# A change to a kernel

A Trainium2 kernel in raw Bass. Each change is traced through the code before it is run; then its result is given, and at the end why.

## The inputs

From the reference program:

~~~python
kernel_name = 'mk_decoder_postln_d1_seqx_r8_d43e91'
~~~

The reference program's inputs, by name, type and shape:

~~~text
x: float32 [8, 128, 256]
ctx_2048: float32 [8, 128, 256]
L0_attn_W: float32 [512, 256]
L0_attn_b: float32 [512]
L0_xattn_time_decay: float32 [256]
L0_xattn_time_first: float32 [256]
L0_ffn_W_up: float32 [1024, 256]
L0_ffn_b_up: float32 [1024]
L0_ffn_W_down: float32 [128, 1024]
L0_ffn_b_down: float32 [128]
L0_ffn_W_q: float32 [1024, 128]
L0_ffn_keys: float32 [8, 45, 2, 64]
L0_ffn_down_embed: float32 [2048, 128]
L0_ffn_up_embed: float32 [2048, 256]
~~~

## The kernel

This version passes the check below. Parts that the changes do not touch are left out, as marked.

~~~python
from contextlib import ExitStack
import concourse.bass as bass
from concourse import mybir
F32 = mybir.dt.float32
BF16 = mybir.dt.bfloat16
I32 = mybir.dt.int32
U32 = mybir.dt.uint32
ALU = mybir.AluOpType
ACT = mybir.ActivationFunctionType
AX_X = mybir.AxisListType.X
P = 128
def decoder_kernel(nc, xT_in, ctxT_in, attn_WT, attn_b, time_decay, time_first, W_upT, b_up, W_downT, b_down,
                   W_q, keys_T, down_embed_T, up_embed, out, a_scratch):
    D, TOK = xT_in.shape
    T = out.shape[1]
    KC = D // P
    PAR = 2
    GT = PAR * T
    GROUPS = TOK // GT
    SEQ = KC * PAR
    CROSS = W_upT.shape[1]
    CC = CROSS // P
    QC = W_q.shape[0] // P
    HH, DK, PH, NK = keys_T.shape
    HEADS = QC
    HALVES = 2
    K8 = 8
    SLOTS = HEADS * K8
# ... lines 29 to 32 left out
    NQ = 4
# ... lines 34 to 39 left out
    assert 2 * SLOTS == P and PAR * NB * BANKP == 512 and D == 256
    with ExitStack() as ctx:
# ... lines 42 to 52 left out
        bup = sb("bup", [P, CC], F32)
        wdn = sb("wdn", [P, CC, P], F32)
        bdn = sb("bdn", [P, 1], F32)
        score_w = sb("score_w", [P, HALVES, HEADS * NK], F32)
# ... lines 57 to 60 left out
        rank_id = sb("rank_id", [P, K8, SLOTS], BF16)
# ... lines 62 to 66 left out
        xT = sb("xT", [P, KC, GT], F32)
        vT = sb("vT", [P, KC, GT], F32)
        gates = sb("gates", [P, SEQ, T], F32)
        y = sb("y", [P, KC, GT], F32)
        sq = sb("sq", [P, KC, GT], F32)
        x1 = sb("x1", [P, KC, GT], F32)
        W = KC * GT
        aa = sb("aa", [P, W + 1], F32)
        x2 = aa[:, 1:W + 1].rearrange("p (k t) -> p k t", k=KC)
        x2keep = sb("x2keep", [P, KC, GT], F32)
        rstd = sb("rstd", [P, GT], F32)
        scr = sb("scr", [P, 2 * CC * GT], F32)
        eb = scr[:, 0:2 * W]
        ea = scr[:, 2 * W:4 * W]
        num = scr[:, 4 * W:5 * W]
        q = scr[:, 5 * W:6 * W]
        kv = scr[:, 6 * W:7 * W]
        uk = scr[:, 7 * W:8 * W]
# ... lines 85 to 88 left out
        bb = sb("bb", [P, W + 1], F32)
        values = bb[:, 1:W + 1]
        h1 = scr[:, 0:CC * GT].rearrange("p (c t) -> p c t", c=CC)
        hT = sb("hT", [P, GT], F32)
        NS = PAR * SLOTS
        sval = sb("sval", [P, PAR, HALVES, HEADS, K8], F32)
        sidx = sb("sidx", [P, PAR, HALVES, HEADS, K8], U32)
        sums = scr[:, 0:PAR * HEADS * K8 * K8].rearrange("p (r h e) -> p r h e", r=PAR, h=HEADS)
        pick = scr[:, 4 * W:6 * W].bitcast(BF16).rearrange("p (x i s) -> p x i s", i=K8, s=SLOTS)
        index = scr[:, 2 * W:4 * W].bitcast(BF16).rearrange("p (x i s) -> p x i s", i=K8, s=SLOTS)
        sc = sb("sc", [P, PAR, HEADS, K8], F32)
        pk = sb("pk", [P, PAR, HEADS, K8], U32)
        rank = sb("rank", [P, PAR, HALVES, SLOTS], BF16)
        pij = scr[:, 0:2 * NS].bitcast(U32).rearrange("p (r x s) -> p r x s", r=PAR, x=HALVES)
        ixy = scr[:, 2 * NS:4 * NS].rearrange("p (r x s) -> p r x s", r=PAR, x=HALVES)
        flat = sb("flat", [P, NS], I32)
        ab_i = sb("ab_i", [P, 2, NS], I32)
        bp = sb("bp", [P, 2, NS], F32)
        a16 = sb("a16", [P, NS], BF16)
        esc = sb("esc", [P, PAR * HEADS, K8], F32)
        esum = sb("esum", [P, PAR * HEADS], F32)
        bT = sb("bT", [P, T], BF16)
# ... lines 111 to 116 left out
        oh_rowT = [oh_rowT_own[:, n] for n in range(2)] + [oh_row[:, n * QP:(n + 1) * QP, :] for n in range(2)]
        oh_col = sb("oh_col", [P, NB, T], BF16)
        Z3 = sb("Z3", [P, 3, NB, GT], BF16)
        neg_ident = sb("neg_ident", [P, P], BF16)
# ... lines 121 to 126 stand in the diff
        w3 = sb("w3", [P, 3, T], BF16)
        wcol = sb("wcol", [P, 2, 3, PAR * NB, QP], BF16)
        stats = sb("stats", [P, PAR, 6], F32)
        mv = sb("mv", [P, PAR, 2], F32)
# ... lines 131 to 135 left out
        bank = [ctx.enter_context(nc.psum_tensor(f"bank{i}", [P, 512], F32)) for i in range(8)]
        ps_pair = (bank[2], bank[1])
        ps_out = (bank[0], bank[1])
        ps_ring = (bank[3], bank[4], bank[6], bank[7])
        ps_gather = (bank[6], bank[7], bank[2], bank[1])
        ps_ln = bank[5]
        ps_turn = bank[0]
        s_x_first = sem("x_of_first_group_loaded")
        s_ctx_first = sem("ctx_of_first_group_loaded")
        s_x = sem("x_loaded")
        s_ctx = sem("ctx_loaded")
# ... lines 147 to 158 left out
        s_gv = sem("gates_values_ready")
# ... lines 160 to 163 left out
        s_y = sem("ln_input_ready")
        s_mean = sem("mean_ready")
        s_cen = sem("centred_ready")
        s_sq = sem("squares_ready")
        s_var = sem("variance_ready")
        s_rstd = sem("rstd_ready")
        s_ln = sem("ln_ready")
# ... lines 171 to 177 left out
        s_aa = sem("value_sums_ready")
        s_num = sem("numerator_step")
# ... lines 180 to 186 left out
        s_simused = sem("sim_used")
# ... lines 188 to 194 left out
        s_ib = [sem(f"rows_broadcast_quarter{n}") for n in range(NQ)]
        s_ohr = sem("onehot_row_ready")
        s_ohrT = [sem(f"onehots_turned_quarter{n}") for n in range(NQ)]
# ... lines 198 to 215 left out
        s_ro = sem("out_rstd_ready")
        s_ob = sem("out_normed")
        s_store = sem("out_stored")
        BASE, DMA_BASE = 1, 16
# ... lines 220 to 234 stand in the diff
            sp.dma_start(wq[:, :, :], W_q.rearrange("(c p) d -> p c d", p=P)).then_inc(s_w_query, 16)
            sp.wait_ge(s_zeros, 3)
            for hh in range(HH):
                sp.dma_start(keys[hh * DK:(hh + 1) * DK, :, hh * NK:(hh + 1) * NK], keys_T[hh]).then_inc(s_w_query, 16)
            sp.dma_start(deT[:, :, :].rearrange("p a b -> p (a b)"), down_embed_T).then_inc(s_w_down_embed, 16)
            sp.dma_start(ue[:, :, :].rearrange("p b d -> p (b d)"),
                         up_embed.rearrange("(a b) d -> a (b d)", b=NB)).then_inc(s_w_up_embed, 16)
            def rows(g):
                sp.wait_ge(s_abp, g + 1)
                sp.dma_start(a_scratch[bass.ds(g, 1), :, :].rearrange("o t s -> t (o s)"), a16[:, :]).then_inc(s_scr, 16)
                sp.wait_ge(s_a, g * NBANK + BASE)
                sp.wait_ge(s_scr, g * 16 + 16)
                for n in range(NQ):
                    pairs = slice(n * QP, (n + 1) * QP)
                    sp.dma_start(oh_row[:, pairs, :].rearrange("p t s -> p (t s)"),
                                 a_scratch[bass.ds(g, 1), pairs, :].rearrange("o t s -> o (t s)").broadcast_to([P, QP * P])
                                 ).then_inc(s_ib[n], 16)
            def turn_rows(g, n):
                if n < 2:
                    sp.wait_ge(s_ohr, g * NQ + n + 1)
                else:
                    sp.wait_ge(s_g, g * NQ + NQ + BASE)
                    sp.wait_ge(s_ohrT[n - 2], g * 16 + 16)
                sp.dma_start_transpose(oh_rowT[n], oh_row[:, n * QP:(n + 1) * QP, :].rearrange("p t s -> p (t s)")
                                       ).then_inc(s_ohrT[n], 16)
            def store(g):
                sp.wait_ge(s_ob, g * PAR + PAR + BASE)
                sp.dma_start(out.rearrange("(g r) t d -> g t r d", r=PAR)[bass.ds(g, 1)].rearrange("o t r d -> (o t) r d"),
                             ob[:, :, :]).then_inc(s_store, 16)
            def one_round(experts, mixers, ahead):
# ... lines 265 to 278 left out
            sp.wait_ge(s_store, 16 * GROUPS + DMA_BASE)
        @block.gpsimd
        def _(pool):
            for s in primed:
                pool.sem_inc(s, BASE)
# ... lines 284 to 298 left out
            nc.gpsimd.memset(keys[:, :, :], 0.0).then_inc(s_zeros, 1)
            nc.gpsimd.iota(rank_id[:, :, :], [[1, K8], [0, SLOTS]], base=0, channel_multiplier=0,
                           allow_small_or_imprecise_dtypes=True)
            nc.gpsimd.iota(row_id[:, :], [[0, 1]], base=0, channel_multiplier=1, allow_small_or_imprecise_dtypes=True)
# ... lines 303 to 313 stand in the diff
                    pool.wait_ge(s_ctx_first, 16)
                else:
                    pool.wait_ge(s_ctx, g * 16)
                nc.gpsimd.tensor_tensor(num, ea[:, W:2 * W], vT[:, :, :].rearrange("p k t -> p (k t)"), ALU.mult)
                pool.wait_ge(s_aa, g + 1)
                nc.gpsimd.tensor_tensor(uk, ea[:, 0:W], aa[:, 0:W], ALU.mult).then_inc(s_num, 1)
                pool.wait_ge(s_num, g * 2 + 1)
                nc.gpsimd.tensor_tensor(num, num, uk, ALU.add).then_inc(s_num, 1)
            def one_round(experts, mixers, ahead):
# ... lines 323 to 334 stand in the diff
        def _(act):
            act.dma_start(ba[:, :], attn_b).then_inc(s_bias, 16)
            act.dma_start(decay[:, :], time_decay).then_inc(s_bias, 16)
            act.dma_start(first[:, :], time_first).then_inc(s_bias, 16)
            act.dma_start(bup[:, :], b_up).then_inc(s_bias, 16)
# ... lines 340 to 344 left out
            def attn(g):
                gate_ps = ps_ln[:, :].rearrange("p (s t) -> p s t", t=T)
                act.wait_ge(s_params, g * 2 + 1)
                for k in range(KC):
                    sl = slice(k * PAR, (k + 1) * PAR)
                    last = nc.scalar.activation(gates[:, sl, 1:T], gate_ps[:, sl, 1:T], ACT.Tanh,
# ... lines 351 to 358 stand in the diff
                                     scale=0.5).then_inc(s_gv, 1)
            def mean(g, n):
                act.wait_ge(s_cen, g * 2 + n + 1)
                nc.scalar.activation(warm[:, 0:1], eps[:, 0:1], ACT.Sqrt)
                nc.scalar.activation(sq[:, :, :], (x1, x2)[n][:, :, :], ACT.Square).then_inc(s_sq, 1)
# ... lines 364 to 370 stand in the diff
                for c in range(KC):
                    last = nc.scalar.activation(uk[:, c * GT:(c + 1) * GT], x1[:, c, :], ACT.Identity,
                                                bias=first[:, c:c + 1])
                last.then_inc(s_uk, 1)
            def wkv1(g):
                act.wait_ge(s_ebx, g + 1)
                nc.scalar.activation(eb, eb, ACT.Exp).then_inc(s_eb, 1)
                act.wait_ge(s_eax, g + 1)
                nc.scalar.activation(ea, ea, ACT.Exp).then_inc(s_ea, 1)
            def keep(g):
                act.wait_ge(s_ln, g * 2 + 2)
                if not first_group(g):
                    act.wait_ge(s_kept_used, g)
                nc.scalar.copy(x2keep[:, :, :], x2[:, :, :]).then_inc(s_keep, 1)
            def up(g, j):
# ... lines 386 to 392 stand in the diff
                    act.wait_ge(s_w_down, 32)
                act.wait_ge(s_down, g + 1)
                nc.scalar.activation(hT[:, :], ps_ln[:, 0:GT], ACT.Identity, bias=bdn[:, 0:1]).then_inc(s_h, 1)
            def score_weights():
                act.wait_ge(s_keyq, 1)
                for hf in range(HALVES):
                    last = nc.scalar.copy(score_w[:, hf, :], ps_pair[hf][:, 0:HEADS * NK])
                last.then_inc(s_score_w, 1)
            def indices(g):
                act.wait_ge(s_simused, g * PAR + PAR)
                for r in range(PAR):
                    for hf in range(HALVES):
                        last = nc.scalar.copy(
                            index[:, r * HALVES + hf].rearrange("p i (h k) -> p i h k", h=HEADS),
                            sidx[:, r, hf].rearrange("p h i -> p i h").unsqueeze(3).broadcast_to([P, K8, HEADS, K8]))
                last.then_inc(s_index, 1)
            def z(g, n, part):
                ready = (s_z, s_zrest[0], s_zrest[1])[part]
                act.wait_ge(ready, g * NBANK + n + 1)
                if n == 0 and part == 0:
                    act.wait_ge(s_g, g * NQ + BASE)
                nc.scalar.copy(Z3[:, part, 2 * n:2 * n + 2, :].rearrange("p b t -> p (b t)"),
                               ps_ring[n % 4][:, :]).then_inc(s_zpart[part], 1)
            def z_step(g, i):
                for part in range(3):
                    if 0 <= i - part < NBANK:
                        z(g, i - part, part)
# ... lines 420 to 422 left out
            def slots(g):
                act.wait_ge(s_abpT, g + 1 + BASE)
                nc.scalar.copy(bT[:, :], ps_ln[:, 0:T])
                nc.scalar.copy(pT[:, :], ps_ln[:, T:2 * T]).then_inc(s_slotT, 1)
            def weigh(g, half_of):
                c = slice(half_of * T // 2, (half_of + 1) * T // 2)
                act.wait_ge(s_m, g * 2 + half_of + 1)
                nc.scalar.activation(wr[:, 0, c], zs[:, c], ACT.Silu).then_inc(s_tw, 1)
            def spread(g, n):
                act.wait_ge(s_a, g * NBANK + n + 1 + BASE)
# ... lines 433 to 441 left out
            def out_stats(g, r):
                if r == PAR - 1:
                    act.wait_ge(s_vo, g * PAR + PAR)
                    nc.scalar.activation(vo[:, :], mv[:, :, 1], ACT.Sqrt, bias=eps[:, 0:1]).then_inc(s_ro, 1)
            def one_round(experts, mixers, ahead):
                mean(mixers, 1)
                var(mixers, 1)
                weigh(experts, 0)
                weigh(experts, 1)
                for n in range(4):
                    up(mixers, n)
                down(mixers)
                if ahead is not None:
                    attn(ahead)
# ... lines 456 to 462 left out
                if ahead is not None:
                    mean(ahead, 0)
                spread(experts, 7)
                turned(experts, 6)
                if ahead is not None:
                    var(ahead, 0)
                turned(experts, 7)
                for i in range(4):
                    z_step(mixers, i)
                choose2(mixers)
                keep(mixers)
                z_step(mixers, 4)
                if ahead is not None:
                    uk_sum(ahead)
                z_step(mixers, 5)
                if ahead is not None:
                    wkv1(ahead)
                for i in range(6, 8):
                    z_step(mixers, i)
                slots(mixers)
                for i in range(8, 10):
                    z_step(mixers, i)
                out_stats(experts, 0)
                out_stats(experts, 1)
            attn(0)
# ... lines 488 to 515 stand in the diff
            weigh(GROUPS - 1, 1)
            spread(GROUPS - 1, 0)
            for n in range(1, NBANK):
                spread(GROUPS - 1, n)
# ... lines 520 to 524 left out
        def _(dve):
# ... lines 526 to 547 left out
            def mean(g, n):
                dve.wait_ge(s_mean, g * 2 + n + 1)
                nc.vector.tensor_tensor((x1, x2)[n][:, :, :], y[:, :, :],
                                        ps_ln[:, 0:GT].unsqueeze(1).broadcast_to([P, KC, GT]),
                                        ALU.subtract).then_inc(s_cen, 1)
            def var(g, n):
                d = (x1, x2)[n]
                dve.wait_ge(s_rstd, g * 2 + n + 1)
                (first_step, mix_step)[n](g, nc.vector.reciprocal(rstd[:, :], rstd[:, :]))
                dve.wait_ge(s_cen, g * 2 + n + 1)
                nc.vector.tensor_tensor(d[:, :, :], d[:, :, :], rstd[:, :].unsqueeze(1).broadcast_to([P, KC, GT]),
                                        ALU.mult).then_inc(s_ln, 1)
            def scan(g):
                if first_group(g):
                    dve.wait_ge(s_neg, 1)
                    nc.vector.tensor_scalar(w_neg[:, :], w_neg[:, :], -1.0, None, ALU.mult).then_inc(s_setup, 1)
                    dve.wait_ge(s_setup, 1)
# ... lines 565 to 571 stand in the diff
                return t.rearrange("p (s t) -> p s t", t=T)
            def wkv1(g):
                dve.wait_ge(s_ln, g * 2 + 1)
                for s in range(SEQ):
                    c = s // PAR
                    last = nc.vector.tensor_tensor_scan(pmax[:, s, :], w_neg[:, c:c + 1].broadcast_to([P, T]),
                                                        k[:, s * T:(s + 1) * T], NEG, ALU.add, ALU.max)
                last.then_inc(s_pmax, 1)
                dve.wait_ge(s_pmax, g + 1)
                nc.vector.tensor_tensor(by_sequence(eb[:, W:2 * W]), by_sequence(k), pmax, ALU.subtract)
                for c in range(KC):
                    sl = slice(c * PAR, (c + 1) * PAR)
                    last = nc.vector.scalar_tensor_tensor(
                        by_sequence(eb[:, c * GT:(c + 1) * GT]), prev_max[:, sl, :], w_neg[:, c:c + 1],
                        pmax[:, sl, :], ALU.add, ALU.subtract)
                last.then_inc(s_ebx, 1)
                dve.wait_ge(s_ebx, g + 1)
                dve.wait_ge(s_uk, g + 1)
                first_step(g, nc.vector.tensor_tensor(by_sequence(q), prev_max, by_sequence(uk), ALU.max))
                nc.vector.tensor_tensor(by_sequence(ea[:, 0:W]), prev_max, by_sequence(q), ALU.subtract)
                nc.vector.tensor_tensor(ea[:, W:2 * W], uk, q, ALU.subtract).then_inc(s_eax, 1)
            def wkv2(g):
                wkv_restart()
                dve.wait_ge(s_eb, g + 1)
                if first_group(g):
                    dve.wait_ge(s_ctx_first, 16)
                else:
                    dve.wait_ge(s_ctx, g * 16)
                wkv_step(g, nc.vector.tensor_tensor(kv, eb[:, W:2 * W], flat2(vT), ALU.mult))
                dve.wait_ge(s_keep, g + BASE)
                nc.vector.tensor_tensor_scan(aa[:, 1:W + 1], eb[:, 0:W], kv, 0.0, ALU.mult, ALU.add).then_inc(s_aa, 1)
                wkv_step(g, nc.vector.tensor_tensor_scan(bb[:, 1:W + 1], eb[:, 0:W], eb[:, W:2 * W], 0.0,
                                                         ALU.mult, ALU.add))
            def wkv3(g):
                dve.wait_ge(s_ea, g + 1)
                wkv_step(g, nc.vector.tensor_tensor(den, ea[:, 0:W], bb[:, 0:W], ALU.mult))
                wkv_step(g, nc.vector.tensor_tensor(den, den, ea[:, W:2 * W], ALU.add))
                wkv_step(g, nc.vector.reciprocal(den, den))
                dve.wait_ge(s_num, g * 2 + 2)
                wkv_step(g, nc.vector.tensor_tensor(num, num, den, ALU.mult))
                nc.vector.tensor_tensor(flat2(y), num, k, ALU.add).then_inc(s_y, 1)
            def best(g, r):
                dve.wait_ge(s_sim, g * PAR + r + 1)
                carry_wait()
                for hf in range(HALVES):
                    ps = ps_ring[2 * r + hf]
                    for h in range(HEADS):
                        last = nc.vector.max(sval[:, r, hf, h, :], ps[:, h * NK:(h + 1) * NK])
                mix_step(g, last, True)
                for hf in range(HALVES):
                    ps = ps_ring[2 * r + hf]
                    for h in range(HEADS):
                        last = nc.vector.max_index(sidx[:, r, hf, h, :], sval[:, r, hf, h, :],
                                                   ps[:, h * NK:(h + 1) * NK])
                last.then_inc(s_simused, 1)
            def choose1(g):
                if first_group(g):
                    dve.wait_ge(s_tables, 1)
                for r in range(PAR):
                    last = nc.vector.tensor_tensor(
                        sums[:, r].rearrange("p h (i j) -> p h i j", i=K8),
                        sval[:, r, 0].unsqueeze(3).broadcast_to([P, HEADS, K8, K8]),
                        sval[:, r, 1].unsqueeze(2).broadcast_to([P, HEADS, K8, K8]), ALU.add)
                mix_step(g, last, True)
                for r in range(PAR):
                    for h in range(HEADS):
                        last = nc.vector.max(sc[:, r, h, :], sums[:, r, h, :])
                mix_step(g, last)
            def choose2(g):
                sc2 = sc[:, :, :, :].rearrange("p r h k -> p (r h) k")
                nc.vector.tensor_tensor(esc[:, :, :], sc2, sc2[:, :, 0:1].broadcast_to([P, PAR * HEADS, K8]),
                                        ALU.subtract).then_inc(s_top, 1)
                for r in range(PAR):
                    for h in range(HEADS):
                        last = nc.vector.max_index(pk[:, r, h, :], sc[:, r, h, :], sums[:, r, h, :])
                mix_step(g, last)
            def choose3(g):
                pkf = pk[:, :, :, :].rearrange("p r h k -> p r (h k)")
                nc.vector.tensor_scalar(pij[:, :, 0, :], pkf, 3, None, ALU.logical_shift_right)
                mix_step(g, nc.vector.tensor_scalar(pij[:, :, 1, :], pkf, K8 - 1, None, ALU.bitwise_and))
                mix_step(g, nc.vector.tensor_copy(rank[:, :, :, :], pij[:, :, :, :]))
                ranks = rank[:, :, :, :].rearrange("p r x s -> p (r x) s")
                mix_step(g, nc.vector.tensor_tensor(
                    pick, ranks.unsqueeze(2).broadcast_to([P, PAR * HALVES, K8, SLOTS]),
                    rank_id[:, :, :].unsqueeze(1).broadcast_to([P, PAR * HALVES, K8, SLOTS]), ALU.is_equal))
                dve.wait_ge(s_index, g + 1)
                mix_step(g, nc.vector.tensor_tensor(pick, pick, index, ALU.mult))
                mix_step(g, nc.vector.tensor_tensor(pick[:, :, 0:4], pick[:, :, 0:4], pick[:, :, 4:8], ALU.add))
                mix_step(g, nc.vector.tensor_tensor(pick[:, :, 0:2], pick[:, :, 0:2], pick[:, :, 2:4], ALU.add))
                mix_step(g, nc.vector.tensor_tensor(ixy[:, :, :, :].rearrange("p r x s -> p (r x) s"),
                                                    pick[:, :, 0], pick[:, :, 1], ALU.add))
                mix_step(g, nc.vector.scalar_tensor_tensor(flat[:, :].rearrange("p (r s) -> p r s", r=PAR),
                                                           ixy[:, :, 0, :], float(NK), ixy[:, :, 1, :],
                                                           ALU.mult, ALU.add))
            def choose4(g):
                nc.vector.tensor_scalar(ab_i[:, 0, :], flat[:, :], 4, None, ALU.arith_shift_right)
                mix_step(g, nc.vector.tensor_scalar(ab_i[:, 1, :], flat[:, :], NB - 1, None, ALU.bitwise_and))
                dve.wait_ge(s_abpT, g + BASE)
# ... lines 670 to 672 left out
                mix_step(g, nc.vector.tensor_reduce(esum[:, :], esc[:, :, :], AX_X, ALU.add))
                mix_step(g, nc.vector.reciprocal(esum[:, :], esum[:, :]))
                nc.vector.tensor_tensor(bp[:, 1, :].rearrange("p (s k) -> p s k", k=K8), esc[:, :, :],
                                        esum[:, :].unsqueeze(2).broadcast_to([P, PAR * HEADS, K8]),
                                        ALU.mult).then_inc(s_abp, 1)
            def col(g):
                dve.wait_ge(s_tables, 2)
                dve.wait_ge(s_slotT, g + 1 + BASE)
                dve.wait_ge(s_a, g * NBANK + BASE)
                for n in range(NQ):
# ... lines 683 to 687 left out
            def row(g, n):
                dve.wait_ge(s_ib[n], g * 16 + 16)
                o = oh_row[:, n * QP:(n + 1) * QP, :]
                nc.vector.tensor_scalar(o, o, row_id[:, 0:1], None, ALU.is_equal).then_inc(s_ohr, 1)
            def gather(g, n):
                dve.wait_ge(s_g, g * NQ + n + 1 + BASE)
                if n >= 2:
                    dve.wait_ge(s_gsum, g * NQ + n - 1)
                nc.vector.tensor_tensor(
                    zsel[n % 2], ps_gather[n][:, :].rearrange("p (t b) -> p t b", b=NB),
                    oh_col[:, :, n * QP:(n + 1) * QP].rearrange("p b t -> p t b"), ALU.mult).then_inc(s_gused, 1)
            def gather_sum(g, n):
                dve.wait_ge(s_gused, g * NQ + n + 1)
                nc.vector.tensor_reduce(zs[:, n * QP:(n + 1) * QP], zsel[n % 2], AX_X,
                                        ALU.add).then_inc(s_gsum, 1)
            def weigh1(g, half_of):
                c = slice(half_of * T // 2, (half_of + 1) * T // 2)
                dve.wait_ge(s_gsum, g * NQ + half_of * 2 + 2)
                nc.vector.tensor_tensor(zs[:, c], zs[:, c], pT[:, c], ALU.mult).then_inc(s_m, 1)
# ... lines 707 to 713 left out
            def wcols(g, n):
                dve.wait_ge(s_a, g * NBANK + max(n - 1, 0) * 2 + BASE)
# ... lines 716 to 722 left out
            def out_stats(g, r):
                dve.wait_ge(s_out, g * PAR + r + 1 + BASE)
                exp_step(g, nc.vector.bn_stats(stats[:, r, :], ps_out[r][:, 0:D]), True)
                nc.vector.bn_aggr(mv[:, r, :], stats[:, r, :]).then_inc(s_vo, 1)
            def out_norm(g, r):
# ... lines 728 to 731 left out
                nc.vector.tensor_scalar(ob[:, r, :], ps_out[r][:, 0:D], mv[:, r, 0:1], vo[:, r:r + 1],
                                        ALU.subtract, ALU.mult).then_inc(s_ob, 1)
# ... lines 734 to 737 left out
            def one_round(experts, mixers, ahead):
                gather(experts, 0)
                mean(mixers, 1)
# ... lines 741 to 744 left out
                var(mixers, 1)
# ... lines 746 to 757 left out
                if ahead is not None:
                    scan(ahead)
                wcols(experts, 3)
                if ahead is not None:
                    mean(ahead, 0)
                choose1(mixers)
                choose2(mixers)
                if ahead is not None:
                    var(ahead, 0)
                choose3(mixers)
                choose4(mixers)
                if ahead is not None:
                    wkv1(ahead)
                    wkv2(ahead)
                row(mixers, 0)
                row(mixers, 1)
                if ahead is not None:
                    wkv3(ahead)
                row(mixers, 2)
                row(mixers, 3)
# ... lines 778 to 783 left out
            scan(0)
            mean(0, 0)
            var(0, 0)
            wkv1(0)
            restart()
# ... lines 789 to 811 stand in the diff
                one_round(g, g + 1, g + 2 if g + 2 < GROUPS else None)
            for n in range(2):
                gather(GROUPS - 1, n)
                gather_sum(GROUPS - 1, n)
# ... lines 816 to 819 left out
            for n in range(2, NQ):
# ... lines 821 to 832 left out
        def _(pe):
            def mm(out_, lhsT, rhs, start, stop):
                return nc.tensor.matmul(out_, lhsT, rhs, start=start, stop=stop)
            def attn(g):
                if first_group(g):
                    pe.wait_ge(s_w_attn, 16)
                    pe.wait_ge(s_x_first, 16)
                else:
                    pe.wait_ge(s_x, g * 16)
                if not (isinstance(g, int) and g < 3):
                    pe.wait_ge(s_ob, g * PAR - 2 * PAR + BASE)
                for d in range(2 * KC):
                    for k in range(KC):
                        last = mm((ps_ln, ps_out[0])[d // KC][:, (d % KC) * GT:(d % KC + 1) * GT],
                                  wa[:, k, d * P:(d + 1) * P], xT[:, k, :], k == 0, k == KC - 1)
                    if d % KC == KC - 1:
                        last.then_inc(s_params, 1)
            def mean(g, n):
                if first_group(g):
                    pe.wait_ge(s_const, 1)
                if n == 1:
                    pe.wait_ge(s_slotT, g + BASE)
                pe.wait_ge(s_y, g * 2 + n + 1 + BASE)
                for k in range(KC):
                    last = mm(ps_ln[:, 0:GT], mean_w[:, :], y[:, k, :], k == 0, k == KC - 1)
                last.then_inc(s_mean, 1)
            def var(g, n):
                pe.wait_ge(s_sq, g * 2 + n + 1)
                for k in range(KC):
                    last = mm(ps_ln[:, GT:2 * GT], mean_w[:, :], sq[:, k, :], k == 0, k == KC - 1)
                last.then_inc(s_var, 1)
            def up(g, j):
                if first_group(g):
                    pe.wait_ge(s_w_up, 16)
                if j == 0:
                    pe.wait_ge(s_zpart[2], g * NBANK + BASE)
                if j >= 2 and not first_group(g):
                    pe.wait_ge(s_gused, (g - 1) * NQ + j - 1)
                pe.wait_ge(s_ln, g * 2 + 2)
                for c in (2 * j, 2 * j + 1):
                    for k in range(KC):
                        last = mm(ps_ring[j][:, (c % 2) * GT:(c % 2 + 1) * GT],
                                  wup[:, k, c * P:(c + 1) * P], x2[:, k, :], k == 0, k == KC - 1)
                last.then_inc(s_up, 1)
            def down(g):
                if first_group(g):
                    pe.wait_ge(s_w_down, 32)
# ... lines 880 to 886 stand in the diff
                for c in range(QC):
                    hf, hp = c // (QC // 2), c % (QC // 2)
                    last = mm(ps_pair[hf][:, hp * HH * NK:(hp + 1) * HH * NK], wq[:, c, :], keys[:, c, :], True, True)
                last.then_inc(s_keyq, 1)
            def sim(g, r):
                if first_group(g):
                    pe.wait_ge(s_score_w, 1)
                pe.wait_ge(s_h, g + 1)
                for hf in range(HALVES):
                    last = mm(ps_ring[2 * r + hf][:, 0:HEADS * NK], hT[:, r * T:(r + 1) * T], score_w[:, hf, :],
                              True, True)
                last.then_inc(s_sim, 1)
            def z(g, n):
                if first_group(g):
# ... lines 901 to 904 left out
                if n >= 4:
                    pe.wait_ge(s_zpart[2], g * NBANK + n - 3 + BASE)
                for j in range(2):
                    last = mm(ps_ring[n % 4][:, j * GT:(j + 1) * GT], deT[:, :, 2 * n + j], hT[:, :], j == 0, j == 1)
# ... lines 909 to 914 left out
            def z_step(g, i):
                if i < NBANK:
                    z(g, i)
                for part in range(2):
                    if 0 <= i - 1 - part < NBANK:
                        z_rest(g, i - 1 - part, part)
            def slots(g):
                pe.wait_ge(s_abp, g + 1)
                if not (isinstance(g, int) and g == GROUPS - 1):
                    pe.wait_ge(s_ln, g * 2 + 3)
                for i in range(2):
                    last = nc.tensor.transpose(ps_ln[:, i * T:(i + 1) * T], bp[:, i, :], ident[:, :])
                last.then_inc(s_abpT, 1)
            def gather(g, n):
                if n == 0:
                    pe.wait_ge(s_zpart[2], g * NBANK + NBANK + BASE)
                    pe.wait_ge(s_ast, g * NBANK + BASE)
                if n == 3:
                    pe.wait_ge(s_ob, g * PAR + BASE)
                pe.wait_ge(s_ohr, g * NQ + n + 1)
                for i in range(QP):
                    t = n * QP + i
                    for part in range(3):
                        for r, rows in enumerate(half_rows):
                            last = mm(ps_gather[n][rows, i * NB:(i + 1) * NB], oh_row[:, t, rows],
                                      Z_of[part][:, t, r, :], part == 0, part == 2)
                last.then_inc(s_g, 1)
            def spread(g, n):
                if n == 0:
                    pe.wait_ge(s_gused, g * NQ + NQ)
                if n % 2 == 0:
                    pe.wait_ge(s_ohrT[n // 2], g * 16 + 16)
                    pe.wait_ge(s_wcol, g * NQ + n // 2 + 1)
# ... lines 948 to 957 left out
            def turn(g, n):
                if n == 0 and not (isinstance(g, int) and g > GROUPS - 3):
                    pe.wait_ge(s_gv, g + 3)
                pe.wait_ge(s_at, g * NBANK + n + 1)
                pe.wait_ge(s_ast, g * NBANK + n + BASE)
# ... lines 963 to 965 left out
            def outp(g, n):
                r, quarter = n // 4, n % 4
                if n == 0 and not (isinstance(g, int) and g > GROUPS - 3):
                    pe.wait_ge(s_gv, g + 3)
                if n == 0:
                    pe.wait_ge(s_ast, g * NBANK + NBANK + BASE)
                    pe.wait_ge(s_keep, g + 1 + BASE)
                    pe.wait_ge(s_ob, g * PAR + BASE)
                    for rr in range(PAR):
                        for k in range(KC):
                            last = nc.tensor.matmul(ps_out[rr][:, k * P:(k + 1) * P], x2keep[:, k, rr * T:(rr + 1) * T],
                                                    ident[:, :], start=k == 0, stop=False, skip_group_check=True)
                    last.then_inc(s_kept_used, 1)
                for b in range(quarter * NB // 4, (quarter + 1) * NB // 4):
                    last = nc.tensor.matmul(ps_out[r][:, 0:D], A[:, r, b, :], ue[:, b, :],
# ... lines 981 to 983 left out
            def one_round(experts, mixers, ahead):
                gather(experts, 0)
                mean(mixers, 1)
                gather(experts, 1)
                var(mixers, 1)
                gather(experts, 2)
                gather(experts, 3)
                for j in range(4):
                    up(mixers, j)
# ... lines 993 to 995 left out
                if ahead is not None:
                    attn(ahead)
# ... lines 998 to 1001 left out
                if ahead is not None:
                    mean(ahead, 0)
# ... lines 1004 to 1007 left out
                if ahead is not None:
                    var(ahead, 0)
                z_step(mixers, 0)
                turn(experts, 7)
                z_step(mixers, 1)
                for i in range(2, 7):
                    z_step(mixers, i)
                    outp(experts, i - 2)
                slots(mixers)
                for i in range(7, 10):
                    z_step(mixers, i)
                    outp(experts, i - 2)
# ... lines 1020 to 1036 stand in the diff
            for g in range(GROUPS - 1):
                one_round(g, g + 1, g + 2 if g + 2 < GROUPS else None)
            for n in range(NQ):
                gather(GROUPS - 1, n)
# ... lines 1041 to 1047 left out
def kernel(x, ctx_2048, L0_attn_W, L0_attn_b, L0_xattn_time_decay, L0_xattn_time_first, L0_ffn_W_up, L0_ffn_b_up,
# ... lines 1049 to 1054 left out
    def cols(a):
# ... lines 1056 to 1058 left out
    B, T, D = x.shape
    heads, nk, halves, dk = L0_ffn_keys.shape
    arrays = {
# ... lines 1062 to 1064 left out
        "attn_b": cols(L0_attn_b),
        "time_decay": cols(L0_xattn_time_decay),
        "time_first": cols(L0_xattn_time_first),
        "W_upT": lay(np.asarray(L0_ffn_W_up).T),
        "b_up": cols(L0_ffn_b_up),
        "W_downT": lay(np.asarray(L0_ffn_W_down).T),
        "b_down": cols(L0_ffn_b_down),
# ... lines 1072 to 1084 left out
~~~

## The check

Each version is built for the chip and then run in the instruction-level simulator with its race detector on. The run must end, and the outputs must be finite and agree with the reference within bounds. A version can fail by a data race, a semaphore race, a deadlock, NaN or inf, wrong values, a read of memory that it has not written, or a refusal by the build. The simulator fills memory that was never written with NaN and refuses most reads of bytes that still belong to an earlier tile.

## Change 1, to the kernel above

~~~diff
--- before.py
+++ after.py
@@ -121,6 +121,13 @@
         A_own = sb("A", [P, T, PAR, NB], F32)
         A = A_own[:, :, :, :].rearrange("p t r b -> p r b t")
         AT = sb("AT", [P, 2, QUADS * P], F32)
+        at_first = A_own[:, :, :, :].rearrange("p t r b -> p (t r b)")
+        h1_first = at_first[:, 0:CC * GT].rearrange("p (c t) -> p c t", c=CC)
+        values_second = at_first[:, CC * GT:CC * GT + W]
+        def h1_of(g):
+            return h1_first if g == 0 else h1
+        def values_of(g):
+            return values_second if g == 1 else values
         zsel_own = sb("zsel", [P, QP, NB], F32)
         zs = sb("zs", [P, T], F32)
         wr = sb("wr", [P, 2, T], F32)
@@ -220,15 +227,18 @@
         primed = (s_keep, s_y, s_slotT, s_abpT, s_zpart[2], s_g, s_a, s_ast, s_out, s_ob)
         def first_group(g):
             return isinstance(g, int) and g == 0
-        def load_inputs(eng, g, s_x, s_ctx):
+        def load_x(eng, g, s_x):
             cols = bass.ds(g * GT, GT)
             eng.dma_start(xT[:, :, :], xT_in.rearrange("(k p) t -> p k t", p=P)[:, :, cols]).then_inc(s_x, 16)
+        def load_ctx(eng, g, s_ctx):
+            cols = bass.ds(g * GT, GT)
             eng.dma_start(vT[:, :, :], ctxT_in.rearrange("(k p) t -> p k t", p=P)[:, :, cols]).then_inc(s_ctx, 16)
         block = ctx.enter_context(nc.Block())
         @block.sync
         def _(sp):
-            load_inputs(sp, 0, s_x_first, s_ctx_first)
+            load_x(sp, 0, s_x_first)
             sp.dma_start(wa[:, :, :], attn_WT.rearrange("(k p) d -> p k d", p=P)).then_inc(s_w_attn, 16)
+            load_ctx(sp, 0, s_ctx_first)
             sp.dma_start(wup[:, :, :], W_upT.rearrange("(k p) d -> p k d", p=P)).then_inc(s_w_up, 16)
             sp.dma_start(wdn[:, :, :], W_downT.rearrange("(k p) d -> p k d", p=P)).then_inc(s_w_down, 16)
             sp.dma_start(bdn[:, :], b_down).then_inc(s_w_down, 16)
@@ -303,11 +313,12 @@
             nc.gpsimd.iota(iota_b[:, :, :], [[1, NB], [0, QP]], base=0, channel_multiplier=0,
                            allow_small_or_imprecise_dtypes=True).then_inc(s_tables, 1)
             nc.gpsimd.memset(wcol[:, :, :, :, :], 0.0).then_inc(s_tables, 1)
-            def load(g):
-                if first_group(g):
-                    return
+            def next_x(g):
+                pool.wait_ge(s_y, g * 2 - 1 + BASE)
+                load_x(pool, g, s_x)
+            def next_ctx(g):
                 pool.wait_ge(s_y, g * 2 + BASE)
-                load_inputs(pool, g, s_x, s_ctx)
+                load_ctx(pool, g, s_ctx)
             def wkv3(g):
                 pool.wait_ge(s_ea, g + 1)
                 if first_group(g):
@@ -323,12 +334,14 @@
                 if ahead is not None:
                     wkv3(ahead)
                 if ahead is not None and ahead + 1 < GROUPS:
-                    load(ahead + 1)
-            load(0)
+                    next_x(ahead + 1)
+                    next_ctx(ahead + 1)
+            next_x(1)
             wkv3(0)
-            load(1)
+            next_ctx(1)
+            next_x(2)
             wkv3(1)
-            load(2)
+            next_ctx(2)
             for g in range(GROUPS - 1):
                 one_round(g, g + 1, g + 2 if g + 2 < GROUPS else None)
         @block.scalar
@@ -351,8 +364,10 @@
                                                 bias=ba_half[:, k:k + 1], scale=0.5)
                 last.then_inc(s_tanh, 1)
                 act.wait_ge(s_params, g * 2 + 2)
+                if g == 1:
+                    act.wait_ge(s_y, 1 + BASE)
                 for k in range(KC):
-                    nc.scalar.activation(values[:, k * GT:(k + 1) * GT], ps_out[0][:, k * GT:(k + 1) * GT], ACT.Tanh,
+                    nc.scalar.activation(values_of(g)[:, k * GT:(k + 1) * GT], ps_out[0][:, k * GT:(k + 1) * GT], ACT.Tanh,
                                          bias=ba[:, KC + k:KC + k + 1])
                 act.wait_ge(s_tanh, g + 1)
                 nc.scalar.activation(gates[:, :, 1:T], gates[:, :, 1:T], ACT.Identity, bias=half[:, 0:1],
@@ -364,7 +379,7 @@
             def var(g, n):
                 act.wait_ge(s_var, g * 2 + n + 1)
                 nc.scalar.activation(rstd[:, :], ps_ln[:, GT:2 * GT], ACT.Sqrt, bias=eps[:, 0:1]).then_inc(s_rstd, 1)
-                if n == 1:
+                if n == 1 and not first_group(g):
                     nc.scalar.activation(warm[:, 0:1], eps[:, 0:1], ACT.Silu)
             def uk_sum(g):
                 act.wait_ge(s_ln, g * 2 + 1)
@@ -386,7 +401,7 @@
                 act.wait_ge(s_up, g * (CC // 2) + j + 1)
                 for c in (2 * j, 2 * j + 1):
                     ps = ps_ring[j][:, (c % 2) * GT:(c % 2 + 1) * GT]
-                    last = nc.scalar.activation(h1[:, c, :], ps, ACT.Silu, bias=bup[:, c:c + 1])
+                    last = nc.scalar.activation(h1_of(g)[:, c, :], ps, ACT.Silu, bias=bup[:, c:c + 1])
                 last.then_inc(s_h1, 1)
             def down(g):
                 if first_group(g):
@@ -488,28 +503,26 @@
             mean(0, 0)
             var(0, 0)
             uk_sum(0)
+            attn(1)
             wkv1(0)
             mean(0, 1)
             var(0, 1)
+            mean(1, 0)
+            var(1, 0)
             for n in range(4):
                 up(0, n)
             score_weights()
+            uk_sum(1)
+            keep(0)
             down(0)
-            keep(0)
-            attn(1)
-            mean(1, 0)
+            wkv1(1)
             indices(0)
-            var(1, 0)
             for i in range(4):
                 z_step(0, i)
             choose2(0)
-            for i in range(4, 7):
-                z_step(0, i)
-            uk_sum(1)
-            for i in range(7, 10):
+            for i in range(4, 10):
                 z_step(0, i)
             slots(0)
-            wkv1(1)
             for g in range(GROUPS - 1):
                 one_round(g, g + 1, g + 2 if g + 2 < GROUPS else None)
             weigh(GROUPS - 1, 0)
@@ -565,7 +578,7 @@
                     dve.wait_ge(s_const, 2)
                 dve.wait_ge(s_gv, g + 1)
                 first_step(g, nc.vector.tensor_tensor_scan(flat2(y), gates[:, :, :].rearrange("p s t -> p (s t)"),
-                                                           values, 0.0, ALU.mult, ALU.add))
+                                                           values_of(g), 0.0, ALU.mult, ALU.add))
                 nc.vector.tensor_tensor(y[:, :, :], y[:, :, :], xT[:, :, :], ALU.add).then_inc(s_y, 1)
             k = flat2(x1)
             def by_sequence(t):
@@ -789,23 +802,22 @@
             wkv2(0)
             wkv3(0)
             mean(0, 1)
+            dve.wait_ge(s_cen, 2)
+            scan(1)
             var(0, 1)
+            mean(1, 0)
+            var(1, 0)
+            wkv1(1)
+            wkv2(1)
             best(0, 0)
-            scan(1)
             best(0, 1)
-            mean(1, 0)
             choose1(0)
-            var(1, 0)
             choose2(0)
             choose3(0)
             choose4(0)
-            wkv1(1)
-            row(0, 0)
-            row(0, 1)
-            wkv2(1)
             wkv3(1)
-            row(0, 2)
-            row(0, 3)
+            for n in range(NQ):
+                row(0, n)
             col(0)
             restart()
             for g in range(GROUPS - 1):
@@ -880,7 +892,7 @@
                 for c in range(CC):
                     if c % 2 == 0:
                         pe.wait_ge(s_h1, g * (CC // 2) + c // 2 + 1)
-                    last = mm(ps_ln[:, 0:GT], wdn[:, c, :], h1[:, c, :], c == 0, c == CC - 1)
+                    last = mm(ps_ln[:, 0:GT], wdn[:, c, :], h1_of(g)[:, c, :], c == 0, c == CC - 1)
                 last.then_inc(s_down, 1)
             def score_weights():
                 pe.wait_ge(s_w_query, 48)
@@ -1020,17 +1032,22 @@
             attn(0)
             mean(0, 0)
             var(0, 0)
+            pe.wait_ge(s_ln, 1)
+            attn(1)
+            pe.wait_ge(s_gv, 2)
             mean(0, 1)
             var(0, 1)
-            for n in range(4):
+            pe.wait_ge(s_rstd, 2)
+            mean(1, 0)
+            up(0, 0)
+            var(1, 0)
+            for n in range(1, 4):
                 up(0, n)
             score_weights()
+            pe.wait_ge(s_rstd, 3)
             down(0)
             sim(0, 0)
             sim(0, 1)
-            attn(1)
-            mean(1, 0)
-            var(1, 0)
             for i in range(10):
                 z_step(0, i)
             slots(0)
~~~

### Trace

1. Hunks in diff order:
- `at_first`, `h1_first`, `values_second`: views of `A_own`, picked by `h1_of(0)` and `values_of(1)`.
- `load_inputs` is split into `load_x` and `load_ctx` (xT, vT, `s_x`, `s_ctx`); SP loads `wa` between them.
- Pool: `next_x` waits `s_y` one lower than before; `next_ctx` keeps the old wait; the prologue and `one_round` call both.
- ACT `attn`: extra `s_y` wait at g == 1, values go to `values_of(g)`; the Silu warm-up is skipped for group 0; `up` writes `h1_of(g)`.
- ACT prologue: `attn(1)`, `mean(1,0)`, `var(1,0)`, `uk_sum(1)`, `wkv1(1)` move earlier, the last ahead of `indices(0)`.
- DVE prologue: `scan(1)` through `wkv2(1)` move ahead of `best(0,*)`; `wkv3(1)` stays after `choose4(0)`.
- PE: `down` reads `h1_of(g)`; `attn(1)`, `mean(1,0)`, `var(1,0)` move earlier with four added waits (`s_ln`, `s_gv`, `s_rstd` twice); banks 0 and 5.

2. Sizes. `2 * SLOTS == P` gives SLOTS 64 and HEADS 8. D = 256 gives KC 2. `ps_ring[j]` holds two GT columns in a 512-wide bank, and four `up` steps cover two c each, so GT = 256, T = 128, CC = 8. Then W = 512 and `scr` has 2*8*256 = 4096 = 8W columns. With NB = 16 (shift by 4, mask NB-1), `A_own` has 128*2*16 = 4096 columns; `h1_first` takes 0:2048 and `values_second` 2048:2560. Both fit.

3. Is `A_own` still in use as scratch when group 0's A is written? Spreads of group 0 sit in `one_round(0, 1, 2)`. ACT has by then waited `s_down` >= 1 (PE finished reading `h1_first`) and `s_cen` >= 3 (DVE `mean(1,0)`, behind `scan(1)`). The exact A writes are left out, but these waits precede the whole round on ACT. Closed as far as printed.

4. Can x(1) overwrite xT too soon? `next_x(1)` waits `s_y` >= 2*1-1+1 = 2: the primed 1 plus `scan(0)`, whose final add reads xT. PE `attn(0)` precedes that through `s_params` and `s_gv`. `next_ctx(1)` waits 3, after `wkv3(0)`. `next_x(2)` waits 4, after `scan(1)`; `next_ctx(2)` waits 5. Each count names one increment in the DVE order scan(0), wkv3(0), scan(1), wkv3(1). Closed.

5. With x arriving earlier, can `attn(g)` write `bb` values while `wkv3(g-1)` reads `bb`? At g = 1 the values go to `values_second`. At g = 2 ACT first passes `mean(1,1)`, waiting `s_cen` >= 4, a DVE step behind `wkv3(1)`. Closed. Gates for group 1 are written after `s_params` >= 3, which needs x(1), which needs `scan(0)`. Closed.

6. PSUM. PE waits `s_ln` >= 1 before `attn(1)`, so `ps_ln` has been read by DVE `mean(0,0)` and ACT `var(0,0)`. `s_gv` >= 2 before `mean(0,1)` covers ACT's reads of bank 5 and bank 0. `s_rstd` >= 2 precedes `mean(1,0)`, and `s_rstd` >= 3 precedes `down(0)`; DVE `mean(1,0)` read bank 5 before that via `s_cen` to `s_sq` to `s_var`. Bank use is guarded as the Trainium skill's PSUM page asks, by bank.

7. Deadlock? PE `mean(1,0)` needs `s_y` >= 4, that is `scan(1)`, which DVE issues before `var(0,1)` and which needs `s_gv` 2 from ACT, ahead of `wkv1(0)`. `up(0,0)` needs `s_ln` 2 from DVE `var(0,1)`, which needs `s_rstd` 2, already passed. ACT `wkv1(1)` needs `s_ebx` 2 from DVE `wkv1(1)`, which needs `s_uk` 2 from ACT `uk_sum(1)`, earlier on ACT. No cycle in the printed waits; the step helpers' bodies are left out.

8. `scr` lifetimes under the new DVE order. `eb` = 0:1024, `ea` = 1024:2048, `num` = 2048:2560, `q` = 2560:3072, `kv` = 3072:3584, `uk` = 3584:4096. Group 0's expert scratch: `sums` = 2*8*64 = 1024 columns at 0:1024; `index` = `scr[:, 2 * W:4 * W]`, 1024:2048; `pick` = `scr[:, 4 * W:6 * W]`, 2048:3072. `sums` overwrites `eb` after `wkv2(1)` has used it, on the same engine. That one is a spent buffer.

9. What of `ea`? ACT runs `wkv1(1)`, ending in `activation(ea, ea, ACT.Exp).then_inc(s_ea, 1)`, then `indices(0)`, which waits only `s_simused` >= 2 and writes `index`: 4 * 8 * 64 = 2048 bf16, exactly columns 1024:2048, all of `ea`. The consumers of `ea` for group 1 are pool `wkv3(1)` and DVE `wkv3(1)`. DVE's `tensor_tensor(den, ea[:, 0:W], bb[:, 0:W], ALU.mult)` now comes after `choose4(0)`, and `choose3(0)` waited `s_index` >= 1, so it reads index bits as `ea`, in order but wrong.

10. Is pool ordered against that write? Pool reads `ea[:, W:2 * W]` after `s_ea` >= 2 and `ea[:, 0:W]` after `s_aa` >= 2, then increments `s_num`. `s_simused` comes from DVE `best(0,1)`, and no printed wait of DVE before it concerns `s_num` at group 1; that wait is in `wkv3(1)`. So nothing makes ACT's `index` write follow pool's reads. The engines synchronise only by semaphores, as the Trainium skill's architecture page states; queue order on ACT does nothing for pool.

11. A second pair: pool writes `num` at 2048:2560 as soon as `s_ea` is 2, while DVE `choose3(0)` writes and reads `pick` at 2048:3072. DVE's only wait for pool, `s_num` >= 4, follows in `wkv3(1)`. Also unordered, and a write against a write. The former order put `wkv1(1)` after `choose4(0)`, so these lifetimes did not overlap.

12. Weighing. The loads, banks and `A_own` views hold. The `scr` overlap does not: pool's `ea` reads race ACT's `index` write and pool's `num` races DVE's `pick`, on any schedule, because no semaphore path exists. Wrong values from step 9 would also follow. A race report, met during the run, is forecast first.

Verdict before the run: it fails with a data race (chance of passing: 4 in 100).

### Result

The version failed with a data race.

~~~text
RaceCondition: Single-core race (core 0)
WRITE(scr) without proper synchronization with prior op READ(scr) which is Pool instruction #29, but this WRITE is only synchronized with Pool instructions through #25.
Prior Instruction I-196 :  PL TensorTensor wait:S[value_sums_ready]>=2 out=[dt.float32@scr_set+3584:[[4096, 128], [1, 512]]] in=[dt.float32@scr_set+1024:[[4096, 128], [1, 512]], dt.float32@aa_set:[[513, 128], [1, 512]]] op=AluOpType.mult  update:S[numerator_step]++1
Current Instruction I-297 : ACT TensorCopy wait:S[sim_used]>=2 out=[dt.bfloat16@scr_set+2048:[[8192, 128], [1, 512]]] in=[dt.uint32@sidx_set:[[256, 128], [1, 8], [8, 8], [0, 8]]] 
~~~

## Trying a fix

Steps 9 to 11 found it: Pool #29, I-196, reads `scr` from byte offset 1024 + 3072 of group 1's `ea[:, 0:W]` operand's span, as named by `value_sums_ready` >= 2, while ACT's I-297 writes `index` after `sim_used` >= 2. A repair must retire group 1's wkv scratch before `best(0, 1)` signals.

~~~diff
--- before.py
+++ after.py
@@ -810,4 +810,5 @@
             wkv1(1)
             wkv2(1)
+            wkv3(1)
             best(0, 0)
             best(0, 1)
@@ -816,5 +817,4 @@
             choose3(0)
             choose4(0)
-            wkv3(1)
             for n in range(NQ):
                 row(0, n)
~~~

`wkv3(1)` waits `s_num` >= 4 and uses `ea` and `num` before `best(0, 1)` raises `s_simused`, so ACT's `index` and DVE's `pick` follow both engines. ACT reaches `wkv1(1)` without needing `best(0, 0)`, so no cycle appears. The fifth count of `s_y` only comes earlier, after the reads of `y` by `mean(1, 0)`. The left-out step helpers and a race that the first report hid remain the risks; a pass is likely. Chance of passing: 84 in 100.

The patched version passed the check.

The pass confirms that the reordered DVE queue ends the reported race; the patched version was not run on a chip. The patch cures the fault: the wait of `wkv3(1)` now stands before the count that frees ACT. No run tested `num` against `pick` alone. Given up is Pool's overlap with group 0's choice. By the printed waits a place between `best(0, 0)` and `best(0, 1)` would also serve; this was not run, and the step helpers are left out. "A repair must" is too strong: ACT could instead wait in `indices(0)` for a count that `wkv3(1)` raises, such as `s_y` >= 5, with `wkv3(1)` ahead of `choose1(0)`. The try's "byte offset 1024 + 3072" is right only as byte 4096 of `scr`, which is float32 column 1024, where `ea` starts; it is not an offset within the span of `ea`. The 3584 in the message is the output `uk`.

## Why change 1 failed

The rule is the Trainium skill's architecture page: engines run in parallel and synchronise only through semaphores, and unsynchronised access is a real hazard. Before the change, DVE `wkv1(1)` followed `choose4(0)` and ACT `wkv1(1)` followed `slots(0)`, so group 0's choice was used up first. A chip would be harmed (not run): by the code, DVE `wkv3(1)` also reads `ea` after `index` overwrote it.

The trace in hindsight. The forecast of a data race was right. Steps 9 and 10 decided it.

Step 11, "as soon as `s_ea` is 2": Pool also waits `s_ctx` >= 16 before writing `num`, and `next_x(2)` before it waits `s_y` >= 4.

Step 11, "DVE's only wait for pool": `choose1(0)` waits `s_tables` and `wkv3(0)` waits `s_num` >= 2; neither covers group 1.

The `num` against `pick` race holds by the code of the failing version but was not reported; the patched version lacks it, since `wkv3(1)` waits `s_num` >= 4 ahead of `choose3(0)`.

The message bears out two sizes of step 2: the row of 4096 columns and W = 512. Steps 3 and 7 leaned on left-out lines.

To carry over. When a stage is hoisted ahead of another that shares a scratch buffer through views, list each view's columns and check that every use of the old contents comes before the next write. A read or a write on another engine needs a semaphore path to that next write; a read on the writer's own engine must stand before it in the queue, and a same-engine wait is often required too.
